# A change to a kernel

A Trainium2 kernel in raw Bass. Each change is traced through the code before it is run; then its result is given, and at the end why.

## The inputs

From the reference program:

~~~python
kernel_name = 'mk_vit_tower_d4_tok_img768_r4_21cdc2'
~~~

The reference program's inputs, by name, type and shape:

~~~text
x: float32 [64, 3, 96, 96]
L0_tok_W: float32 [192, 768]
L0_tok_b: float32 [192]
L0_tok_class_token: float32 [1, 192]
L0_tok_pos_embedding: float32 [37, 192]
L0_attn_w_qkv: float32 [576, 192]
L0_attn_w_proj: float32 [192, 192]
L0_attn_b_proj: float32 [192]
L0_ffn_gate_w: float32 [8, 192]
L0_ffn_gate_b: float32 [8]
L0_ffn_W1: float32 [8, 192, 192]
L0_ffn_B1: float32 [8, 192]
L0_ffn_W3: float32 [8, 192, 192]
L0_ffn_B3: float32 [8, 192]
L0_ffn_W2: float32 [8, 96, 192]
L0_ffn_B2: float32 [8, 192]
L0_ffn_Ws1: float32 [192, 192]
L0_ffn_Bs1: float32 [192]
L0_ffn_Ws3: float32 [192, 192]
L0_ffn_Bs3: float32 [192]
L0_ffn_Ws2: float32 [96, 192]
L0_ffn_Bs2: float32 [192]
L1_attn_ln_w: float32 [192]
L1_attn_ln_b: float32 [192]
L1_attn_wq: float32 [192, 768]
L1_attn_bq: float32 [768]
L1_attn_wk: float32 [192, 768]
L1_attn_bk: float32 [768]
L1_attn_wv: float32 [192, 768]
L1_attn_bv: float32 [768]
L1_attn_wo: float32 [768, 192]
L1_attn_bo: float32 [192]
L1_ffn_ln1_w: float32 [192]
L1_ffn_ln2_w: float32 [192]
L1_ffn_c_attn_w: float32 [576, 192]
L1_ffn_c_proj_w: float32 [192, 192]
L1_ffn_w_g: float32 [8, 192]
L1_ffn_c_fc: float32 [8, 192, 768]
L1_ffn_c_proj_e: float32 [8, 768, 192]
L2_attn_w_qk: float32 [384, 192]
L2_attn_w_v: float32 [192, 192]
L2_attn_w_proj: float32 [192, 192]
L2_attn_b_proj: float32 [192]
L2_attn_w_pos: float32 [16, 3]
L2_attn_b_pos: float32 [16]
L2_attn_gating: float32 [16]
L2_ffn_scale: float32 [192]
L2_ffn_gate_w: float32 [16, 192]
L2_ffn_gate_b: float32 [16]
L2_ffn_w1: float32 [16, 192, 384]
L2_ffn_b1: float32 [16, 384]
L2_ffn_w2: float32 [16, 192, 192]
L2_ffn_b2: float32 [16, 192]
L3_attn_ln_w: float32 [192]
L3_attn_w_comp: float32 [192, 128]
L3_attn_w_qkv: float32 [128, 576]
L3_attn_w_reso: float32 [128, 48]
L3_attn_qn_w: float32 [16]
L3_attn_kn_w: float32 [16]
L3_attn_w_outgate: float32 [128, 192]
L3_attn_head_decay: float32 [12]
L3_attn_temperature: float32 [1]
L3_attn_w_proj: float32 [192, 192]
L3_attn_memn_w: float32 [192]
L3_attn_ffn_ln_w: float32 [192]
L3_attn_w1: float32 [192, 512]
L3_attn_w2: float32 [192, 512]
L3_attn_w3: float32 [512, 192]
L3_ffn_w_fc: float32 [192, 6144]
L3_ffn_w_proj: float32 [6144, 192]
L3_ffn_w_gate: float32 [192, 8]
~~~

## The kernel

This version passes the check below. Parts that the changes do not touch are left out, as marked.

~~~python
from contextlib import ExitStack
import numpy as np
import concourse.bass as bass
from concourse import mybir
F32 = mybir.dt.float32
F32R = mybir.dt.float32r
ALU = mybir.AluOpType
ACT = mybir.ActivationFunctionType
AX = mybir.AxisListType
C = 192
CK = 96
NTOK = 37
IMGS = 3
T = IMGS * NTOK
BATCH = 64
NT = 22
NP = NT * T
WAYS = 4
UB = 474
NB = 5
DIAG = NTOK + T
BIG = 1.0e30
# ... lines 23 to 28 stand in the diff
    for group in text.split():
        names = group.split("|")
# ... lines 31 to 39 left out
def ln_steps(g):
    return f"{g}_stats {g}_aggr {g}_log {g}_rstd {g}_norm "
def rms_steps(g):
    return f"{g}_sq {g}_log {g}_rstd {g}_norm "
def turn_steps(g):
    return f"{g}_tr {g}_cp "
# ... lines 46 to 48 left out
def topk_steps(g):
    return f"{g}_top {g}_keys {g}_repl {g}_mask "
def over(ap, shape):
    return ap.broadcast_to(shape)
# ... lines 53 to 56 left out
    for step in stages:
# ... lines 58 to 65 left out
        step = next(stages, None)
# ... lines 67 to 80 left out
def norm_vector(dve, go, done, B, g, src, dst):
# ... lines 82 to 90 left out
    for c in done:
        go(c, f"{g}_norm")
        dve.tensor_scalar(dst[c], src[c], B[c]["mv"][:, 0:1], B[c]["rstd"][:, 1:2],
                          ALU.subtract, ALU.mult).then_inc(done[c], 1)
# ... lines 95 to 129 left out
def turn_scalar(act, go, done, g, ps, bank, dst, scale=None, bias=None):
    yield f"{g}_cp"
    for c in done:
        go(c, f"{g}_cp")
        if scale is None:
            act.copy(dst[c][:, :, :].rearrange("p o t -> p (o t)"), ps[c][0:CK, bank, 0:2 * T]).then_inc(done[c], 1)
# ... lines 136 to 172 left out
def softmax_vector(dve, go, done, B, S, scale, bias, H):
# ... lines 174 to 191 left out
    for c in done:
        go(c, "sm_sub")
        dve.tensor_tensor(B[c]["P"][:, 0:H, :], B[c]["P"][:, 0:H, :],
                          over(B[c]["hmax"][:, 0:H].unsqueeze(2), [T, H, NTOK]), ALU.subtract).then_inc(done[c], 1)
# ... lines 196 to 227 left out
def probs_copy(copy, go, done, B, ps, step, b, h0):
    yield step
    for c in done:
        go(c, step)
        copy(B[c]["pT"][0:T, h0:h0 + 4, :].rearrange("p h n -> p (h n)"), ps[c][0:T, b, 0:4 * T]).then_inc(done[c], 1)
# ... lines 233 to 245 left out
def topk_vector(dve, go, done, B, g, vals, keys, k, E, mask):
    yield f"{g}_top"
    for c in done:
        go(c, f"{g}_top", B[c]["passed"])
# ... lines 250 to 255 left out
    for c in done:
        go(c, f"{g}_repl", B[c]["passed"])
# ... lines 258 to 262 left out
def vit_tower(nc, d, out):
    root = ExitStack()
    def sb(ctx, name, shape):
        return ctx.enter_context(nc.sbuf_tensor(name, shape, F32))
    def sem(name):
        return root.enter_context(nc.semaphore(name))
    with root:
        K = {}
        resident = load_list(root, sb, d, K, COMMON)
        K["tok_add"] = sb(root, "tok_add", [T, C])
# ... lines 273 to 280 stand in the diff
        ident = K["ident"]
        layer_weights = ExitStack()
        resident += load_list(layer_weights, sb, d, K, LAYER_WEIGHTS[0])
        resident_loaded = sem("resident_loaded")
        with nc.Block() as block:
# ... lines 286 to 289 left out
            @block.vector
            def _(dve):
# ... lines 292 to 297 stand in the diff
                   eps5=eps5, eps6=eps6, m10=m10, ident=ident, sem=sem, sb=sb)
        with layer_weights:
# ... lines 300 to 319 left out
def start_loads(sp, loads, loaded):
    for tile, src in loads:
        idx = tuple(slice(None) for _ in src.shape)
# ... lines 323 to 326 left out
    B = []
    for c in range(WAYS):
        one = {n: sb(ctx, f"L{layer}t{c}_{n}", s) for n, s in {**small, **shapes}.items()}
        B.append(one)
    ps = [ctx.enter_context(nc.psum_tensor(f"L{layer}ps{c}", [128, 2, 512], F32)) for c in range(WAYS)]
# ... lines 332 to 334 left out
    return dict(P=[T, H, NTOK], px=[T, H, T], pT=[128, H, T], kT=[CK, 2, T],
                qx=[CK, 2, IMGS * DIAG], V=[T, C])
# ... lines 337 to 342 left out
def take_experts_back(eng, kind, go, done, B, ps, h_all, yT_all, ident, tile_of):
    if kind == "pool":
        yield "y_cp"
        for c in done:
            go(c, "y_cp")
            eng.tensor_copy(B[c]["xT"][:, :, :], yT_all[:, :, bass.ds(tile_of(c) * T, T)]).then_inc(done[c], 1)
    if kind == "tensor":
        yield "y_tr"
        for c in done:
            go(c, "y_tr")
            for o in range(2):
                mm = eng.transpose(ps[c][0:T, 0, o * CK:(o + 1) * CK], B[c]["xT"][:, o, :], ident[0:CK, 0:CK])
            mm.then_inc(done[c], 1)
    if kind == "vector":
        yield "y_add"
        for c in done:
            go(c, "y_add")
            eng.tensor_tensor(B[c]["hcur"][:, :], ps[c][0:T, 0, 0:C],
                              h_all[:, bass.ds(tile_of(c), 1), :].rearrange("p a c -> p (a c)"),
                              ALU.add).then_inc(done[c], 1)
def width_product(pe, go, done, step, ps, bank, lhsT, rhs, N, at=0):
# ... lines 364 to 369 left out
def store_tile(pool, go, done, B, h_all, xT_all, tile_of, src):
    yield "h_st"
    for c in done:
        go(c, "h_st")
        pool.tensor_copy(h_all[:, bass.ds(tile_of(c), 1), :].rearrange("p a c -> p (a c)"),
                         B[c][src][:, :]).then_inc(done[c], 1)
def store_xT(pool, go, done, B, xT_all, tile_of):
    yield "x_st"
    for c in done:
# ... lines 379 to 392 stand in the diff
SINK = 7
ITERS = 10
def layer0_tokens(nc, d, K, h_all, xT_all, yT_all, combT, eps5, m10, ident, sem, sb, **_):
    H, D, HG, E = 12, 16, 6, 8
    S = steps("embed hcur " + ln_steps("n0") + turn_steps("f0") + "qv q_cp v_cp|q_sq q_ss q_floor q_log q_nrm q_add "
# ... lines 398 to 404 stand in the diff
    zeroed, passed = sem("l0_zeroed"), sem("l0_passed")
    with ExitStack() as ctx:
        shapes = attention_shapes(H, D)
        shapes.update(patch=[128, 6, T], q=[T, H, D], vb=[T, H, NTOK], kv=[T, H, NTOK], small=[T, 8, 12],
                      MX=[12, IMGS, NTOK], MI=[12, 4], rmT=[12, T], lg=[T, 8], gs=[T, 12], gm=[T, 4], sv=[T, 16],
                      keys2=[T, 8], keys8=[T, 8], mask=[T, 8], comb=[T, 16], p=[T, 8], s=[T, 8])
        B, ps = tile_buffers(ctx, nc, sb, 0, shapes)
        share(B, H)
        for b in B:
            b["passed"] = passed
# ... lines 415 to 419 left out
        with nc.Block() as block:
            @block.sync
            def _(sp):
# ... lines 423 to 425 left out
                def fetch(i, done):
                    for c in done:
                        sp.wait_ge(done[c], i * N - (N - S["embed"] - 2))
                        sp.dma_start(B[c]["patch"][:, :, :].rearrange("p k t -> p (k t)"),
                                     d["patches"][bass.ds(WAYS * i + c, 1), :, :].rearrange("a p x -> (a p) x")
# ... lines 431 to 435 left out
            def _(dve):
                for c in done:
# ... lines 438 to 442 left out
                    ins = dve.memset(B[c]["comb"][:, 8:16], 1.0)
                ins.then_inc(zeroed, 1)
                dve.wait_ge(zeroed, 1)
                for c in done:
                    dve.sem_inc(done[c], 1)
                def turn(i, done):
                    def go(c, step, passed=None):
# ... lines 450 to 455 stand in the diff
                        dve.tensor_tensor(HC[c], ps[c][0:T, 0, 0:C], K["tok_add"][:, :], ALU.add).then_inc(done[c], 1)
                    yield from norm_vector(dve, go, done, B, "n0", HC, X)
# ... lines 458 to 604 left out
                    yield "g_s"
                    for c in done:
                        go(c, "g_s")
                        dve.tensor_tensor(B[c]["s"][:, :], B[c]["p"][:, :], K["l0_gate_b"][:, :], ALU.add
                                          ).then_inc(done[c], 1)
                    yield "g_gs"
                    for c in done:
                        go(c, "g_gs")
                        pair = B[c]["s"][:, :].rearrange("p (g e) -> p g e", e=2)
                        dve.tensor_tensor(B[c]["gs"][:, 0:4], pair[:, :, 0], pair[:, :, 1], ALU.add).then_inc(done[c], 1)
                    yield from topk_vector(dve, go, done, B, "gg", "gs", "keys2", 2, 4, [b["gm"][:, :] for b in B])
                    yield "g_pen"
                    for c in done:
                        go(c, "g_pen")
                        dve.tensor_scalar(B[c]["gm"][:, :], B[c]["gm"][:, :], BIG, -BIG, ALU.mult, ALU.add
                                          ).then_inc(done[c], 1)
                    yield "g_sm"
                    for c in done:
                        go(c, "g_sm")
                        dve.tensor_tensor(B[c]["sv"][:, 0:8].rearrange("p (g e) -> p g e", e=2),
                                          B[c]["s"][:, :].rearrange("p (g e) -> p g e", e=2),
                                          over(B[c]["gm"][:, :].unsqueeze(2), [T, 4, 2]), ALU.add).then_inc(done[c], 1)
                    yield from topk_vector(dve, go, done, B, "ge", "sv", "keys8", 2, 8, [b["mask"][:, :] for b in B])
                    yield "g_w"
                    for c in done:
# ... lines 630 to 635 stand in the diff
            @block.scalar
            def _(act):
                act.preload_act_table_set(EXP_LN)
                def turn(i, done):
                    def go(c, step):
                        act.wait_ge(done[c], i * N + (S[step] + 1))
                    def tile_of(c):
                        return WAYS * i + c
# ... lines 644 to 646 left out
                    for c in done:
                        go(c, "q_cp")
                        act.copy(flat[c], ps[c][0:T, 0, 0:C]).then_inc(done[c], 1)
                        go(c, "v_cp")
                        act.copy(B[c]["V"][:, :], ps[c][0:T, 0, C:2 * C]).then_inc(done[c], 1)
# ... lines 652 to 698 left out
                    def go(c, step):
                        pool.wait_ge(done[c], i * N + (S[step] + 1))
                    def tile_of(c):
                        return WAYS * i + c
# ... lines 703 to 718 left out
                    def go(c, step):
                        pe.wait_ge(done[c], i * N + (S[step] + 1))
                    def tile_of(c):
                        return WAYS * i + c
# ... lines 723 to 752 left out
                    yield from turn_tensor(pe, go, done, "f1", X, ps, 0, ident)
# ... lines 754 to 766 left out
def rounded(ap):
    return ap.bitcast(F32R)
def split_product(pe, out_, w, x, start, stop):
    (wh, wl), (xh, xl) = w, x
    pe.matmul(out_, rounded(wh), rounded(xh), start=start, stop=False)
    pe.matmul(out_, rounded(wh), rounded(xl), start=False, stop=False)
    return pe.matmul(out_, rounded(wl), rounded(xh), start=False, stop=stop)
class ExpertPhase:
    def __init__(self, ctx, layer, E, w1_cols, w2_rows, w2_tiles, ahead, nc, d, xT_all, yT_all, combT, sem, sb, ident):
        nm = f"l{layer}e_"
        self.E, self.ahead, self.ident, self.yT_all = E, ahead, ident, yT_all
# ... lines 778 to 786 left out
        self.passed = sem(nm + "passed")
        self.raw1 = sb(ctx, nm + "raw1", [CK, 2, w1_cols])
# ... lines 789 to 795 stand in the diff
        sp.dma_start(self.raw1[:, :, :].rearrange("p k m -> p (k m)"),
                     self.w1_d[e, :, :].rearrange("a p x -> (a p) x")).then_inc(self.raw_loaded, 16)
        sp.dma_start(self.raw2[:, :, :].rearrange("p k m -> p (k m)"),
                     self.w2_d[e, :, :].rearrange("a p x -> (a p) x")).then_inc(self.raw_loaded, 16)
    def sync_program(self, sp):
        self.fetch(sp, slice(0, 1))
        start_loads(sp, self.ahead, self.ahead_loaded)
        with sp.Fori(1, self.E) as e:
            sp.wait_ge(self.weights_ready, e)
            self.fetch(sp, bass.ds(e, 1))
# ... lines 806 to 821 stand in the diff
                pool.memset(self.yT_all[:, :, :], 0.0).then_inc(self.cleared, 1)
        with pool.Fori(1, self.E // 2) as q:
            for s in (0, 1):
                pool.wait_ge(self.out_done, 2 * NB * q + (NB * s - NB + 1))
                self.split_weights(pool, s, bass.ds(2 * q + s, 1), 2 * q + s)
        if self.E % 2:
            pool.wait_ge(self.out_done, NB * (self.E - 2) + 1)
            self.split_weights(pool, 0, slice(self.E - 1, self.E), self.E - 1)
    def high_tokens(self, act):
        for b in range(NB):
            cols = slice(b * UB, (b + 1) * UB)
            act.copy(rounded(self.x[0][:, :, cols]), self.xT_all[:, :, cols]).then_inc(self.x_high, 1)
    def low_tokens(self, dve):
        for b in range(NB):
            cols = slice(b * UB, (b + 1) * UB)
            dve.wait_ge(self.x_high, b + 1)
# ... lines 838 to 844 stand in the diff
        return [w[:, m, o * CK:(o + 1) * CK] for w in self.w2[s]]
    def x_parts(self, k, cols):
        return [x[:, k, cols] for x in self.x]
def experts_gelu(layer, func, ahead, nc, d, K, xT_all, yT_all, combT, sem, sb, ident, **_):
    E, M = 8, 6
    nm = f"l{layer}e_"
# ... lines 851 to 858 left out
    with ExitStack() as ctx:
        phase = ExpertPhase(ctx, layer, E, 128 * M, 128, M, ahead, nc, d, xT_all, yT_all, combT, sem, sb, ident)
        out_done = phase.out_done
        hidden = sb(ctx, nm + "hidden", [128, 2, UB])
        act_out = [sb(ctx, nm + f"act_out_{part}", [128, M, UB]) for part in ("high", "low")]
        spread = sb(ctx, nm + "spread", [CK, UB])
        part = sb(ctx, nm + "part", [CK, 2, UB])
# ... lines 866 to 868 left out
        with nc.Block() as block:
# ... lines 870 to 876 left out
            def _(pe):
                pe.sem_inc(out_done, 1)
                pe.wait_ge(phase.x_split, NB)
                with pe.Fori(0, E // 2) as q:
                    for s in (0, 1):
                        pe.wait_ge(phase.weights_ready, 2 * q + (s + 1))
                        pe.sem_inc(phase.passed, 1)
                        with pe.Fori(0, NB) as b:
                            n = 2 * NB * q + b + s * NB
                            cols = bass.ds(b * UB, UB)
                            pe.wait_ge(spread_copied, n + 1)
                            phase.spread_products(pe, s, psS[0:CK, 0:UB], cols).then_inc(spread_done, 1)
# ... lines 889 to 904 left out
            def _(act):
                act.preload_act_table_set(GELU[func])
                phase.high_tokens(act)
                act.sem_inc(hidden_read, 3)
                act.sem_inc(spread_copied, 1)
                with act.Fori(0, E) as e:
                    with act.Fori(0, NB) as b:
# ... lines 912 to 914 left out
                        act.copy(spread[:, :], psS[0:CK, 0:UB]).then_inc(spread_copied, 1)
# ... lines 916 to 920 left out
            def _(dve):
                phase.low_tokens(dve)
                dve.sem_inc(hidden_split, 2)
                dve.sem_inc(out_read, 1)
                dve.sem_inc(summed, 1)
                dve.wait_ge(phase.cleared, 1)
                with dve.Fori(0, E) as e:
                    with dve.Fori(0, NB) as b:
# ... lines 929 to 931 left out
                        for m in range(M):
                            dve.wait_ge(hidden_read, M * n + (m + 4))
                            dve.tensor_copy(rounded(act_out[0][:, m, :]), hidden[:, m % 2, :]).then_inc(hidden_high, 1)
                            dve.wait_ge(hidden_high, M * n + (m + 1))
                            dve.tensor_tensor(rounded(act_out[1][:, m, :]), hidden[:, m % 2, :], act_out[0][:, m, :],
                                              ALU.subtract).then_inc(hidden_split, 1)
# ... lines 938 to 940 left out
                        dve.tensor_tensor(part[:, :, :], psY[0:CK, :, 0:UB],
                                          over(spread[:, :].unsqueeze(1), [CK, 2, UB]), ALU.mult).then_inc(out_read, 1)
                        dve.wait_ge(out_read, n + 2)
                        dve.tensor_tensor(y, y, part[:, :, :], ALU.add).then_inc(summed, 1)
                dve.wait_ge(summed, E * NB + 1)
def experts_swiglu(layer, E, ahead, nc, d, K, xT_all, yT_all, combT, sem, sb, ident, **_):
# ... lines 947 to 950 left out
    nm = f"l{layer}e_"
# ... lines 952 to 967 left out
    with ExitStack() as ctx:
        phase = ExpertPhase(ctx, layer, E, W1N, CK, A, ahead, nc, d, xT_all, yT_all, combT, sem, sb, ident)
# ... lines 970 to 980 left out
        part = sb(ctx, nm + "part", [CK, 2, UB])
# ... lines 982 to 990 left out
        with nc.Block() as block:
# ... lines 992 to 1013 left out
            def second_products(pe, n, s, cols):
                pe.wait_ge(spread_copied, n + 1)
                phase.spread_products(pe, s, psS[0:CK, 0:UB], cols).then_inc(spread_done, 1)
# ... lines 1017 to 1023 left out
            def expert_products(pe, e, s, last):
# ... lines 1025 to 1027 left out
                if not last:
                    pe.wait_ge(phase.weights_ready, e + 2)
                    pe.sem_inc(phase.passed, 1)
# ... lines 1031 to 1033 left out
            def _(pe):
                pe.sem_inc(out_done, 1)
# ... lines 1036 to 1051 left out
            def scalar_second(act, n):
# ... lines 1053 to 1056 left out
                for a in range(A):
                    act.wait_ge(glu_ready, A * n + (a + 1 + A))
                    act.wait_ge(out_done, n + 1)
                    act.copy(rounded(glu_parts[0][:, a, :]), glu[:, a, :]).then_inc(glu_high, 1)
            def scalar_spread(act, n):
                act.wait_ge(spread_done, n + 1)
                act.wait_ge(out_read, n + 1)
                act.copy(spread[:, :], psS[0:CK, 0:UB]).then_inc(spread_copied, 1)
# ... lines 1065 to 1071 left out
            def _(act):
                phase.high_tokens(act)
                act.sem_inc(spread_copied, 1)
                if gated:
                    act.sem_inc(third_ready, 1)
# ... lines 1077 to 1096 left out
            def vector_first(dve, n, s, first_block=False):
# ... lines 1098 to 1111 left out
                for a in range(A):
# ... lines 1113 to 1119 left out
                    dve.sem_inc(gate_ready, 1)
            def vector_second(dve, n):
# ... lines 1122 to 1130 left out
                for a in range(A):
                    dve.wait_ge(glu_high, A * n + (a + 1))
                    dve.tensor_tensor(rounded(glu_parts[1][:, a, :]), glu[:, a, :], glu_parts[0][:, a, :],
                                      ALU.subtract).then_inc(glu_split, 1)
            def vector_sum(dve, n, s, cols):
# ... lines 1136 to 1144 left out
                dve.tensor_tensor(y, y, part[:, :, :], ALU.add).then_inc(summed, 1)
            def vector_bias(dve, e, s, first_expert=False):
# ... lines 1147 to 1151 left out
                dve.sem_inc(phase.passed, 1)
            @block.vector
            def _(dve):
                phase.low_tokens(dve)
                dve.sem_inc(hidden_read, A)
                dve.sem_inc(glu_ready, A)
                dve.sem_inc(glu_split, A)
                for started in (out_read, summed):
                    dve.sem_inc(started, 1)
# ... lines 1161 to 1165 left out
                def expert(e, s, last):
                    with dve.Fori(0, NB - 1) as b:
                        vector_first(dve, NB * e + b + 1, s)
                        vector_second(dve, NB * e + b + 1)
                        vector_sum(dve, NB * e + b, s, bass.ds(b * UB, UB))
# ... lines 1171 to 1174 left out
                    vector_sum(dve, NB * e + (NB - 1), s, slice((NB - 1) * UB, NB * UB))
# ... lines 1176 to 1181 left out
def capacity_limit(nc, xT_all, yT_all, combT, maskT, sem, sb, **_):
    scanned, kept, cleared = sem("cap_scanned"), sem("cap_kept"), sem("cap_cleared")
    with ExitStack() as ctx:
        count = sb(ctx, "cap_count", [8, NP])
        ones = sb(ctx, "cap_ones", [8, NP])
        with nc.Block() as block:
            @block.vector
            def _(dve):
                dve.memset(ones[:, :], 1.0).then_inc(scanned, 1)
                dve.wait_ge(scanned, 1)
# ... lines 1192 to 1200 stand in the diff
    yield "o"
    for c in done:
        go(c, "o")
        dve.tensor_tensor(per_head(B[c]["o"][:, :], D), per_head(ps[c][0:T, 0, 0:C], D),
                          over(B[c]["hinv"][:, 0:H].unsqueeze(2), [T, H, D]), ALU.mult).then_inc(done[c], 1)
def add2(dve, go, done, step, out_, a, b):
    yield step
    for c in done:
        go(c, step)
        dve.tensor_tensor(out_[c], a[c], b[c], ALU.add).then_inc(done[c], 1)
def router_vector(dve, go, done, B, ps, E, k, gate_b):
# ... lines 1212 to 1218 left out
    yield from topk_vector(dve, go, done, B, "ge", "sv", "keys", k, E, [b["mask"][:, 0:E] for b in B])
    yield "g_sub"
    for c in done:
        go(c, "g_sub")
        dve.tensor_scalar(B[c]["lg"][:, 0:E], B[c]["sv"][:, 0:E], B[c]["max8"][:, 0:1], None, ALU.subtract
                          ).then_inc(done[c], 1)
    yield "g_w"
    for c in done:
        go(c, "g_w")
# ... lines 1228 to 1237 left out
    for c in done:
        go(c, "g_n")
        dve.tensor_scalar(B[c]["comb"][:, 0:E], B[c]["lg"][:, 0:E], B[c]["mv"][:, 1:2], None, ALU.mult
# ... lines 1241 to 1246 left out
ROUTER = "g_cp " + topk_steps("ge") + "g_sub g_exp g_w g_sum g_rc g_n c_tr "
ROUTER_SHAPES = dict(sv=[T, 24], keys=[T, 8], mask=[T, 16], lg=[T, 16], comb=[T, 16])
def layer1_tokens(nc, d, K, h_all, xT_all, yT_all, combT, maskT, eps5, ident, sem, sb, **_):
    H, E, HP, DA = 12, 8, 6, 64
# ... lines 1251 to 1253 left out
        "av", "a.av")
    S = steps("y_cp y_tr y_add " + ln_steps("n0") + ln_steps("n1") + turn_steps("f0") +
# ... lines 1256 to 1262 stand in the diff
    with ExitStack() as ctx:
        shapes = attention_shapes(H, D)
        shapes.update(ROUTER_SHAPES)
        shapes.update(blocks=[128, 2 * H * T], wide=[128, H * DA + HP * T])
        del shapes["px"], shapes["pT"], shapes["V"]
        B, ps = tile_buffers(ctx, nc, sb, 1, shapes)
        for b in B:
# ... lines 1270 to 1275 left out
            b["passed"] = passed
# ... lines 1277 to 1284 left out
        with nc.Block() as block:
            @block.vector
            def _(dve):
# ... lines 1288 to 1293 left out
                for c in done:
                    dve.sem_inc(done[c], 1)
                def turn(i, done, half):
                    def go(c, step, passed=None):
                        dve.wait_ge(done[c], i * N + (S[step] + 1))
                        if passed is not None:
                            dve.sem_inc(passed, 1)
                    def ga(c, step, passed=None):
                        go(c, "a." + step, passed)
                    def tile_of(c):
                        return WAYS * i + c
                    if half == 0:
# ... lines 1306 to 1309 left out
                        for c in done:
                            go(c, "wk_cp")
                            for r in (0, 1):
                                rows = slice(r * DA, (r + 1) * DA)
# ... lines 1314 to 1332 left out
                    else:
                        yield "a.o"
                        for c in done:
                            ga(c, "o")
                            for b, h0, h1 in ((0, 0, 8), (1, 8, 12)):
                                ins = dve.tensor_tensor(per_head(B[c]["wo"][:, h0 * DA:h1 * DA], DA),
                                                        per_head(ps[c][0:T, b, 0:(h1 - h0) * DA], DA),
                                                        over(B[c]["hinv"][:, h0:h1].unsqueeze(2), [T, h1 - h0, DA]),
# ... lines 1341 to 1357 left out
                        for c in done:
                            go(c, "o")
                            dve.tensor_tensor(per_head(O[c], D), per_head(ps[c][0:T, 0, 0:C], D),
                                              over(B[c]["hinv"][:, 0:H].unsqueeze(2), [T, H, D]), ALU.mult
                                              ).then_inc(done[c], 1)
                        yield from add2(dve, go, done, "x2", X, X, [p[0:T, 0, 0:C] for p in ps])
# ... lines 1364 to 1369 stand in the diff
                act.preload_act_table_set(EXP_LN)
                act.wait_ge(zeroed, 1)
                def turn(i, done, half):
                    def go(c, step):
                        act.wait_ge(done[c], i * N + (S[step] + 1))
                    def ga(c, step):
                        go(c, "a." + step)
                    def tile_of(c):
                        return WAYS * i + c
                    if half == 0:
# ... lines 1380 to 1392 left out
                        yield from wide(probs_copy(act.copy, ga, done, B, ps, "pc0", 0, 0))
                        yield from wide(probs_copy(act.copy, ga, done, B, ps, "pc2", 0, 8))
                    else:
                        yield "a.o_cp"
                        for c in done:
                            ga(c, "o_cp")
                            act.copy(B[c]["woT"][:, 0:4, :].rearrange("p f t -> p (f t)"), ps[c][:, 0, 0:4 * T])
                            act.copy(B[c]["woT"][:, 4:6, :].rearrange("p f t -> p (f t)"), ps[c][:, 1, 0:2 * T]
# ... lines 1401 to 1406 left out
                        for c in done:
                            go(c, "v_cp")
                            act.copy(B[c]["wV"][:, 0:C], ps[c][0:T, 0, 256:256 + C]).then_inc(done[c], 1)
                        yield from softmax_scalar(act, go, done, B, H)
                        yield from probs_copy(act.copy, go, done, B, ps, "pc0", 0, 0)
                        yield from probs_copy(act.copy, go, done, B, ps, "pc2", 0, 8)
                        yield from turn_scalar(act, go, done, "fo", ps, 1, oT)
                        yield from norm_scalar(act, go, done, B, "n4", eps5[0:T, :])
                        yield from turn_scalar(act, go, done, "f4", ps, 0, xT, K["l1_ln2_w"])
                        yield from router_scalar(act, go, done, B, E)
                        yield from weights_out(act, "scalar", go, done, B, ps, combT, ident, tile_of, E)
# ... lines 1418 to 1424 stand in the diff
                def turn(i, done, half):
                    def go(c, step):
                        pool.wait_ge(done[c], i * N + (S[step] + 1))
                    def ga(c, step):
                        go(c, "a." + step)
                    def tile_of(c):
                        return WAYS * i + c
                    if half == 0:
                        yield from take_experts_back(pool, "pool", go, done, B, ps, h_all, yT_all, ident, tile_of)
                        yield "w_zero"
                        for c in done:
                            go(c, "w_zero")
                            pool.sem_inc(passed, 1)
# ... lines 1438 to 1447 left out
            def _(pe):
                def turn(i, done, half):
                    def go(c, step):
                        pe.wait_ge(done[c], i * N + (S[step] + 1))
                    def ga(c, step):
                        go(c, "a." + step)
                    def tile_of(c):
                        return WAYS * i + c
# ... lines 1456 to 1487 left out
                    else:
# ... lines 1489 to 1509 left out
                        yield from turn_tensor(pe, go, done, "f4", X, ps, 0, ident)
                        yield from width_product(pe, go, done, "gt", ps, 1, xT, K["l1_gate_w"], E)
                        yield from weights_out(pe, "tensor", go, done, B, ps, combT, ident, tile_of, E)
                        yield "m_tr"
                        for c in done:
                            go(c, "m_tr")
# ... lines 1516 to 1525 left out
        mm.then_inc(done[c], 1)
def layer2_tokens(nc, d, K, h_all, xT_all, yT_all, combT, eps5, ident, sem, sb, **_):
# ... lines 1528 to 1534 stand in the diff
    with ExitStack() as ctx:
        shapes = attention_shapes(H, D)
        shapes.update(ROUTER_SHAPES)
        B, ps = tile_buffers(ctx, nc, sb, 2, shapes)
# ... lines 1539 to 1541 left out
        for b in B:
            b["passed"] = passed
# ... lines 1544 to 1552 left out
        with nc.Block() as block:
            @block.vector
            def _(dve):
# ... lines 1556 to 1561 left out
                dve.tensor_tensor(pos[:, :, :], over(K["rel"][:, 0, :].unsqueeze(1), shape),
                                  over(K["l2_wpos"][:, 0, :].unsqueeze(2), shape), ALU.mult).then_inc(setup, 1)
                n = 1
                for q in (1, 2):
                    dve.wait_ge(setup, n)
                    dve.tensor_tensor(tmp[:, :, :], over(K["rel"][:, q, :].unsqueeze(1), shape),
                                      over(K["l2_wpos"][:, q, :].unsqueeze(2), shape), ALU.mult).then_inc(setup, 1)
# ... lines 1569 to 1595 left out
                for c in done:
                    dve.sem_inc(done[c], 1)
                def turn(i, done, half):
                    def go(c, step, passed=None):
                        dve.wait_ge(done[c], i * N + (S[step] + 1))
                        if passed is not None:
                            dve.sem_inc(passed, 1)
                    def tile_of(c):
                        return WAYS * i + c
                    if half == 0:
# ... lines 1606 to 1621 left out
                        for c in done:
                            go(c, "mix_a")
                            dve.tensor_tensor(B[c]["P"][:, :, :], B[c]["P"][:, :, :],
                                              over(B[c]["hmax"][:, 0:H].unsqueeze(2), shape), ALU.mult).then_inc(done[c], 1)
# ... lines 1626 to 1639 left out
                    else:
# ... lines 1641 to 1645 left out
                        yield from add2(dve, go, done, "h2", HC, HC, [K["l2_bproj"][:, :]] * WAYS)
                        yield from norm_vector(dve, go, done, B, "n1", HC, X)
# ... lines 1648 to 1653 stand in the diff
                act.preload_act_table_set(EXP_LN)
                act.wait_ge(setup, 8)
                act.activation(pos[:, :, :], pos[:, :, :], ACT.Exp).then_inc(setup, 1)
                act.activation(hs[:, 2, :], K["l2_gating"][:, :], ACT.Exp, scale=-1.0).then_inc(setup, 1)
                def turn(i, done, half):
                    def go(c, step):
                        act.wait_ge(done[c], i * N + (S[step] + 1))
                    def tile_of(c):
                        return WAYS * i + c
                    if half == 0:
# ... lines 1664 to 1667 left out
                        for c in done:
                            go(c, "v_cp")
                            act.copy(B[c]["V"][:, :], ps[c][0:T, 0, 256:256 + C]).then_inc(done[c], 1)
                        yield from softmax_scalar(act, go, done, B, H)
                    else:
                        yield from probs_copy(act.copy, go, done, B, ps, "pc0", 0, 0)
                        yield from probs_copy(act.copy, go, done, B, ps, "pc2", 0, 8)
                        yield from turn_scalar(act, go, done, "fo", ps, 1, oT)
                        yield from norm_scalar(act, go, done, B, "n1", eps5[0:T, :])
                        yield from rms_scalar(act, go, done, B, "r1", X, eps5[0:T, :])
                        yield from turn_scalar(act, go, done, "f1", ps, 0, xT, K["l2_scale"])
                        yield from router_scalar(act, go, done, B, E)
                        yield from weights_out(act, "scalar", go, done, B, ps, combT, ident, tile_of, E)
# ... lines 1681 to 1684 left out
                    def go(c, step):
                        pool.wait_ge(done[c], i * N + (S[step] + 1))
                    def tile_of(c):
                        return WAYS * i + c
# ... lines 1689 to 1697 left out
            def _(pe):
                def turn(i, done, half):
                    def go(c, step):
                        pe.wait_ge(done[c], i * N + (S[step] + 1))
                    def tile_of(c):
                        return WAYS * i + c
# ... lines 1704 to 1709 left out
                    else:
# ... lines 1711 to 1713 left out
                        yield from turn_tensor(pe, go, done, "f1", X, ps, 0, ident)
                        yield from width_product(pe, go, done, "gt", ps, 1, xT, K["l2_gate_w"], E)
                        yield from weights_out(pe, "tensor", go, done, B, ps, combT, ident, tile_of, E)
                two_at_once(pe, turn, S, "px0", done)
def layer3_tokens(nc, d, K, h_all, xT_all, yT_all, combT, eps5, eps6, ident, sem, sb, **_):
    H, D, HG, E, DV = 12, 16, 6, 8, 17
    HID = 4
    S = steps("y_cp y_tr y_add " + ln_steps("n0") + rms_steps("r1") + turn_steps("f1") +
              "lat lat_act big big_cp qk_sq qk_ss qk_log qk_rs qk_n qk_w r_cos|r_sin r_add e_min e_exp e_max "
# ... lines 1723 to 1729 stand in the diff
    with ExitStack() as ctx:
        shapes = attention_shapes(H, D)
        shapes.update(ROUTER_SHAPES)
        shapes.update(latT=[128, T], big=[T, 816], rA=[T, 2 * H, D], rB=[T, 2 * H, D], sg=[T, H, 4],
                      pm=[T, 4, H], Vx=[T, H, DV], qs=[T, 3, 2 * H])
        B, ps = tile_buffers(ctx, nc, sb, 3, shapes)
# ... lines 1736 to 1740 left out
        for b in B:
            b["passed"] = passed
# ... lines 1743 to 1751 left out
        with nc.Block() as block:
            @block.vector
            def _(dve):
# ... lines 1755 to 1780 left out
                for c in done:
                    dve.sem_inc(done[c], 1)
                def turn(i, done, half):
                    def go(c, step, passed=None):
                        dve.wait_ge(done[c], i * N + (S[step] + 1))
                        if passed is not None:
                            dve.sem_inc(passed, 1)
                    def tile_of(c):
                        return WAYS * i + c
# ... lines 1790 to 1901 left out
                    else:
# ... lines 1903 to 1933 left out
                        for c in done:
                            go(c, "o")
                            dve.tensor_tensor(per_head(O[c], D), AV[c][:, :, 0:D],
                                              over(B[c]["hsum"][:, 0:H].unsqueeze(2), [T, H, D]), ALU.mult
# ... lines 1938 to 1944 left out
                        yield from add2(dve, go, done, "h3", HC, HC, X)
# ... lines 1946 to 1949 left out
                            ff = B[c]["ff"][:, :, :].rearrange("p f t -> p (f t)")
                            dve.tensor_tensor(ff, ff, ps[c][:, 1, 0:HID * T], ALU.mult).then_inc(done[c], 1)
# ... lines 1952 to 1957 stand in the diff
                act.preload_act_table_set(EXP_LN)
                act.activation(hs[:, 0, :], K["l3_hd"][:, :], ACT.Exp, scale=-1.0).then_inc(setup, 1)
# ... lines 1960 to 1964 left out
                def table(step):
                    if step in ("lat_act", "p_cos", "og", "ff_s"):
                        want = SILU_SIN
                    elif step.endswith(("_log", "_rstd")) or step in ("qk_rs", "e_exp", "p_sig", "p_sig2", "g_exp"):
# ... lines 1969 to 1974 left out
                def turn(i, done, half):
                    def go(c, step):
                        table(step)
                        act.wait_ge(done[c], i * N + (S[step] + 1))
                    def tile_of(c):
                        return WAYS * i + c
                    if half == 0:
                        yield from norm_scalar(act, go, done, B, "n0", eps5[0:T, :])
                        yield from rms_scalar(act, go, done, B, "r1", X, eps6[0:T, :])
# ... lines 1984 to 2048 left out
                    def go(c, step):
                        pool.wait_ge(done[c], i * N + (S[step] + 1))
                    def tile_of(c):
                        return WAYS * i + c
# ... lines 2053 to 2073 left out
                    def go(c, step):
                        pe.wait_ge(done[c], i * N + (S[step] + 1))
                    def tile_of(c):
                        return WAYS * i + c
                    if half == 0:
                        yield from take_experts_back(pe, "tensor", go, done, B, ps, h_all, yT_all, ident, tile_of)
                        yield from turn_tensor(pe, go, done, "f1", O, ps, 0, ident)
# ... lines 2081 to 2125 left out
                        yield from turn_tensor(pe, go, done, "f4", X, ps, 0, ident)
# ... lines 2127 to 2129 left out
def last_tokens(nc, out, h_all, yT_all, ident, sem, sb, **_):
    S = steps("y_cp y_tr y_add")
    N = S["end"]
    done = {c: sem(f"out_tile{c}_steps") for c in range(WAYS)}
    stored = [sem(f"out_stored{c}") for c in range(WAYS)]
    with ExitStack() as ctx:
        B, ps = tile_buffers(ctx, nc, sb, 4, {})
        with nc.Block() as block:
# ... lines 2138 to 2154 left out
            def _(dve):
                for c in done:
                    dve.sem_inc(done[c], 1)
# ... lines 2158 to 2166 left out
            def _(sp):
                for c in done:
                    sp.sem_inc(stored[c], 1)
# ... lines 2170 to 2189 left out
def shape_constants():
# ... lines 2191 to 2201 left out
    row = np.arange(CK)
# ... lines 2203 to 2219 left out
def lay_out(a):
    def kxm(w, rows):
        return w.reshape(w.shape[0] // rows, rows, w.shape[1]).transpose(1, 0, 2)
    def rows(v):
# ... lines 2224 to 2311 left out
~~~

## The check

Each version is built for the chip and then run in the instruction-level simulator with its race detector on. The run must end, and the outputs must be finite and agree with the reference within bounds. A version can fail by a data race, a semaphore race, a deadlock, NaN or inf, wrong values, a read of memory that it has not written, or a refusal by the build. The simulator fills memory that was never written with NaN and refuses most reads of bytes that still belong to an earlier tile.

## Change 1, to the kernel above

~~~diff
--- before.py
+++ after.py
@@ -23,6 +23,7 @@
 PAD = -3.0e38
 MARK = 3.0e38
 ALPHA, LIMIT = 1.702, 7.0
+LOW = 32
 CAP = 592
 def steps(text):
     out, n = {}, 0
@@ -273,8 +274,8 @@
         h_all = sb(root, "h_all", [T, NT, C])
         xT_all = sb(root, "xT_all", [CK, 2, NP])
         yT_all = sb(root, "yT_all", [CK, 2, NP])
-        combT = sb(root, "combT", [40, NP])
-        maskT = combT[32:40, :]
+        combT = sb(root, "combT", [72, NP])
+        maskT = combT[64:72, :]
         eps5 = sb(root, "eps5", [128, 1])
         eps6 = sb(root, "eps6", [128, 1])
         m10 = sb(root, "m10", [128, 1])
@@ -292,6 +293,7 @@
                 dve.memset(eps5[:, :], 1e-5)
                 dve.memset(eps6[:, :], 1e-6)
                 dve.memset(m10[:, :], -10.0)
+                dve.memset(combT[:, :], 0.0)
                 dve.wait_ge(resident_loaded, 16 * len(resident))
                 dve.tensor_tensor(K["tok_add"][:, :], K["tok_base"][:, :], K["tok_pos"][:, :], ALU.add)
         env = dict(nc=nc, d=d, out=out, K=K, h_all=h_all, xT_all=xT_all, yT_all=yT_all, combT=combT, maskT=maskT,
@@ -379,14 +381,18 @@
         go(c, "x_st")
         pool.tensor_copy(xT_all[:, :, bass.ds(tile_of(c) * T, T)], B[c]["xT"][:, :, :]).then_inc(done[c], 1)
 def weights_out(eng, kind, go, done, B, ps, combT, ident, tile_of, E):
-    yield "c_tr"
-    for c in done:
+    step = dict(tensor="c_tr", scalar="c_st", vector="c_low")[kind]
+    yield step
+    for c in done:
+        go(c, step)
         if kind == "tensor":
-            go(c, "c_tr")
-            eng.transpose(ps[c][0:E, 0, 0:T], B[c]["comb"][:, 0:E], ident[0:T, 0:T]).then_inc(done[c], 1)
+            ins = eng.transpose(ps[c][0:E, 0, 0:T], B[c]["comb"][:, 0:E], ident[0:T, 0:T])
+        elif kind == "scalar":
+            ins = eng.copy(rounded(combT[0:E, bass.ds(tile_of(c) * T, T)]), ps[c][0:E, 0, 0:T])
         else:
-            go(c, "c_st")
-            eng.copy(combT[0:E, bass.ds(tile_of(c) * T, T)], ps[c][0:E, 0, 0:T]).then_inc(done[c], 1)
+            ins = eng.tensor_tensor(rounded(combT[LOW:LOW + E, bass.ds(tile_of(c) * T, T)]), ps[c][0:E, 0, 0:T],
+                                    combT[0:E, bass.ds(tile_of(c) * T, T)], ALU.subtract)
+        ins.then_inc(done[c], 1)
 EXP_LN = "natural_log_exp_and_others"
 SILU_SIN = "silu_and_others"
 GELU = {ACT.Gelu: "gelu_and_others", ACT.Gelu_apprx_tanh: "gelu_apprx_tanh_and_others"}
@@ -398,7 +404,7 @@
               "q_rc q_n q_tr q_dg k_cp kx0|kx1 S K_exp|v_one K_off it:%d " % (SINK * ITERS) +
               "T1 T2 rm rm_tr im ix ix_mm ir T3 T4 sm_exp sm_sum sm_inv " + SPREAD + "o " + turn_steps("fo") +
               "proj h1 h2 h_st|" + ln_steps("n1") + turn_steps("f1") + "x_st|gt g_cp g_mx g_sub g_exp g_sum g_rc "
-              "g_p g_s g_gs " + topk_steps("gg") + "g_pen g_sm " + topk_steps("ge") + "g_w c_tr c_st")
+              "g_p g_s g_gs " + topk_steps("gg") + "g_pen g_sm " + topk_steps("ge") + "g_w c_tr c_st c_low")
     N = S["end"]
     done = {c: sem(f"l0_tile{c}_steps") for c in range(WAYS)}
     patch_loaded = [sem(f"l0_patch_loaded{c}") for c in range(WAYS)]
@@ -450,6 +456,8 @@
                         dve.wait_ge(done[c], i * N + (S[step] + 1))
                         if passed is not None:
                             dve.sem_inc(passed, 1)
+                    def tile_of(c):
+                        return WAYS * i + c
                     yield "hcur"
                     for c in done:
                         go(c, "hcur")
@@ -630,6 +638,7 @@
                         go(c, "g_w")
                         dve.tensor_tensor(B[c]["comb"][:, 0:8], B[c]["p"][:, :], B[c]["mask"][:, :], ALU.mult
                                           ).then_inc(done[c], 1)
+                    yield from weights_out(dve, "vector", go, done, B, ps, combT, ident, tile_of, E + 1)
                 with dve.Fori(0, NT // WAYS) as i:
                     run(turn(i, done))
                 run(turn(NT // WAYS, first_tiles(done)))
@@ -789,7 +798,9 @@
         self.raw2 = sb(ctx, nm + "raw2", [w2_rows, w2_tiles, C])
         self.w1 = [[sb(ctx, nm + f"w1_{s}{part}", [CK, 2, w1_cols]) for part in ("high", "low")] for s in (0, 1)]
         self.w2 = [[sb(ctx, nm + f"w2_{s}{part}", [w2_rows, w2_tiles, C]) for part in ("high", "low")] for s in (0, 1)]
-        self.select = [sb(ctx, nm + f"select{s}", [E, CK]) for s in (0, 1)]
+        self.select = [sb(ctx, nm + f"select{s}", [LOW + E, CK]) for s in (0, 1)]
+        self.blank = sem(nm + "blank")
+        self.chosen = sem(nm + "chosen")
         self.xT_all, self.combT = xT_all, combT
         self.x = [sb(ctx, nm + f"x_{part}_part", [CK, 2, NP]) for part in ("high", "low")]
     def fetch(self, sp, e):
@@ -806,16 +817,23 @@
         if self.ahead:
             sp.wait_ge(self.ahead_loaded, 16 * len(self.ahead))
     def split_weights(self, pool, s, e, n):
+        for m, row in enumerate((0, LOW)):
+            pool.sem_inc(self.passed, 1)
+            pool.tensor_copy(rounded(self.select[s][row:row + self.E, :]), over(self.ident[0:self.E, e], [self.E, CK])
+                             ).then_inc(self.chosen, 1)
+            pool.wait_ge(self.chosen, 2 * n + (m + 1))
         pool.wait_ge(self.raw_loaded, 32 * n + 32)
         pool.sem_inc(self.passed, 1)
         pool.tensor_copy(rounded(self.w1[s][0][:, :, :]), self.raw1[:, :, :])
         pool.tensor_copy(rounded(self.w2[s][0][:, :, :]), self.raw2[:, :, :]).then_inc(self.high_ready, 1)
-        pool.tensor_copy(self.select[s][:, :], over(self.ident[0:self.E, e], [self.E, CK]))
         pool.wait_ge(self.high_ready, n + 1)
         pool.tensor_tensor(rounded(self.w1[s][1][:, :, :]), self.raw1[:, :, :], self.w1[s][0][:, :, :], ALU.subtract)
         pool.tensor_tensor(rounded(self.w2[s][1][:, :, :]), self.raw2[:, :, :], self.w2[s][0][:, :, :], ALU.subtract
                            ).then_inc(self.weights_ready, 1)
     def pool_program(self, pool):
+        for s in (0, 1):
+            pool.memset(self.select[s][:, :], 0.0).then_inc(self.blank, 1)
+        pool.wait_ge(self.blank, 2)
         for s in (0, 1):
             self.split_weights(pool, s, slice(s, s + 1), s)
             if s == 0:
@@ -838,7 +856,8 @@
             dve.tensor_tensor(rounded(self.x[1][:, :, cols]), self.xT_all[:, :, cols], self.x[0][:, :, cols],
                               ALU.subtract).then_inc(self.x_split, 1)
     def spread_products(self, pe, s, out_, cols):
-        return pe.matmul(out_, self.select[s][:, :], self.combT[0:self.E, cols], start=True, stop=True)
+        rows = slice(0, LOW + self.E)
+        return pe.matmul(out_, rounded(self.select[s][:, :]), rounded(self.combT[rows, cols]), start=True, stop=True)
     def w1_parts(self, s, k, lo, hi):
         return [w[:, k, lo:hi] for w in self.w1[s]]
     def w2_parts(self, s, m, o):
@@ -1192,9 +1211,10 @@
                 dve.tensor_tensor_scan(count[:, :], ones[:, :], maskT[:, :], 0.0, ALU.mult, ALU.add
                                        ).then_inc(scanned, 1)
                 dve.wait_ge(scanned, 2)
-                dve.scalar_tensor_tensor(combT[0:8, :], count[:, :], CAP + 0.5, combT[0:8, :], ALU.is_lt, ALU.mult
-                                         ).then_inc(kept, 1)
-                dve.wait_ge(kept, 1)
+                for part in (0, LOW):
+                    dve.scalar_tensor_tensor(rounded(combT[part:part + 8, :]), count[:, :], CAP + 0.5,
+                                             combT[part:part + 8, :], ALU.is_lt, ALU.mult).then_inc(kept, 1)
+                dve.wait_ge(kept, 2)
 def per_head(ap, D):
     return ap.rearrange("p (h d) -> p h d", d=D)
 def normed_output(dve, go, done, B, ps, H, D):
@@ -1256,7 +1276,7 @@
               "w_zero|wide_q wq_cp wide_k wk_cp a.S " + first + "a.o a.o_tr a.o_cp wide_out h1 h2 " +
               ln_steps("n2") + ln_steps("n3") + turn_steps("f3") + "qkT v q_dg|k_cp v_cp|kx0|kx1 S " + MAIN + "o " +
               turn_steps("fo") + "proj x2 h3 h_st|" + ln_steps("n4") + turn_steps("f4") + "x_st|gt " + ROUTER +
-              "c_st m_tr m_st")
+              "c_st c_low|m_tr m_st")
     N = S["end"]
     done = {c: sem(f"l1_tile{c}_steps") for c in range(WAYS)}
     zeroed, passed = sem("l1_zeroed"), sem("l1_passed")
@@ -1364,6 +1384,7 @@
                         yield from add2(dve, go, done, "h3", HC, HC, X)
                         yield from norm_vector(dve, go, done, B, "n4", X, X)
                         yield from router_vector(dve, go, done, B, ps, E, 2, None)
+                        yield from weights_out(dve, "vector", go, done, B, ps, combT, ident, tile_of, E)
                 two_at_once(dve, turn, S, "a.o", done)
             @block.scalar
             def _(act):
@@ -1418,7 +1439,7 @@
                         yield "m_st"
                         for c in done:
                             go(c, "m_st")
-                            act.copy(maskT[:, bass.ds(tile_of(c) * T, T)], ps[c][0:E, 1, 0:T]).then_inc(done[c], 1)
+                            act.copy(rounded(maskT[:, bass.ds(tile_of(c) * T, T)]), ps[c][0:E, 1, 0:T]).then_inc(done[c], 1)
                 two_at_once(act, turn, S, "a.o", done)
             @block.gpsimd
             def _(pool):
@@ -1528,7 +1549,7 @@
     H, D, HG, E = 16, 12, 8, 16
     S = steps("y_cp y_tr y_add " + ln_steps("n0") + turn_steps("f0") + "qkT v q_dg|k_cp v_cp|kx0|kx1 S " + SOFTMAX +
               "mix_f mix_a mix_b m_sum m_inv " + SPREAD16 + "o " + turn_steps("fo") + "proj h1 h2 " + ln_steps("n1") +
-              "h3 h_st|" + rms_steps("r1") + turn_steps("f1") + "x_st|gt " + ROUTER + "c_st")
+              "h3 h_st|" + rms_steps("r1") + turn_steps("f1") + "x_st|gt " + ROUTER + "c_st c_low")
     N = S["end"]
     done = {c: sem(f"l2_tile{c}_steps") for c in range(WAYS)}
     zeroed, setup, passed = sem("l2_zeroed"), sem("l2_setup"), sem("l2_passed")
@@ -1648,6 +1669,7 @@
                         yield from add2(dve, go, done, "h3", HC, HC, X)
                         yield from rms_vector(dve, go, done, B, "r1", X, X)
                         yield from router_vector(dve, go, done, B, ps, E, 4, K["l2_gate_b"])
+                        yield from weights_out(dve, "vector", go, done, B, ps, combT, ident, tile_of, E)
                 two_at_once(dve, turn, S, "px0", done)
             @block.scalar
             def _(act):
@@ -1723,7 +1745,7 @@
               "q_tr q_dg|k_cp p_sig p_one p_inv p_amp p_ph p_abs p_cos p_mul p_tmp p_sig2 p_one2 p_inv2 p_lin p_clip p_dec v_x "
               "kx0|kx1 S P_m " + SPREAD + "d_s d_m d_r d_f o " + rms_steps("r2") + turn_steps("fo") +
               "proj og ao x2 h3 " + rms_steps("r3") + turn_steps("f3") + "ff1 ff_s ff_m ff2 h4 h_st " +
-              ln_steps("n4") + turn_steps("f4") + "x_st|gt " + ROUTER + "c_st")
+              ln_steps("n4") + turn_steps("f4") + "x_st|gt " + ROUTER + "c_st c_low")
     N = S["end"]
     done = {c: sem(f"l3_tile{c}_steps") for c in range(WAYS)}
     zeroed, setup, passed = sem("l3_zeroed"), sem("l3_setup"), sem("l3_passed")
@@ -1952,6 +1974,7 @@
                         yield from add2(dve, go, done, "h4", HC, HC, [p[0:T, 0, 0:C] for p in ps])
                         yield from norm_vector(dve, go, done, B, "n4", HC, X)
                         yield from router_vector(dve, go, done, B, ps, E, 2, None)
+                        yield from weights_out(dve, "vector", go, done, B, ps, combT, ident, tile_of, E)
                 two_at_once(dve, turn, S, "kx0", done)
             @block.scalar
             def _(act):
~~~

### Trace

1. Hunks, in order.
 - `LOW = 32` is added. `combT` becomes `[72, NP]`, and `maskT` moves from rows 32:40 to 64:72.
 - Setup: `dve.memset(combT[:, :], 0.0)`.
 - `weights_out`: a third kind, "vector", step `c_low`, writing `combT[32:32+E]`. The scalar write becomes rounded.
 - Layer 0: step list, `tile_of` on the vector engine, and a `c_low` call with `E + 1`.
 - `ExpertPhase`: `select` becomes `[LOW + E, CK]`; semaphores `blank` and `chosen`; `split_weights` copies select twice, first; `pool_program` zeroes both selects.
 - `spread_products`: one F32R matmul over `LOW + E` rows.
 - Capacity: two masked multiplies, `kept` reaches 2.
 - Layers 1 to 3: `c_low` in the step lists and vector programs; a rounded `maskT` write in layer 1.

2. Space. `combT` still takes 2442 × 4 = 9768 bytes per partition and `select` 96 × 4 = 384. A tile reserves its bytes on all partitions, so no growth. The two semaphores per expert phase come from `root`, so they add up over the layers, eight if there are four phases. The whole count is not printed, so the margin cannot be formed.

3. Is every row the wide matmul reads written? For E = 8 the rows are 0:40. High rows 0:8 come from `c_st`, low rows 32:40 from `c_low`, and 8:32 from the setup memset, or from an earlier layer. Layer 0 passes `E + 1` = 9, so rows 32:41, and layer 2 has E = 16, so rows 32:48. Mask rows 64:72 never overlap these. Stale rows are finite and meet zero rows of `select`, which is memset to 0.0 over all `LOW + E` rows, then written on rows 0:E and 32:32+E. Zero times finite is zero; no NaN enters.
 The layer 0 calls on the scalar and tensor engines are left out. `comb[:, 8:16]` is set to 1.0, which fits nine rows there.

4. Is the setup memset ordered before layer 0's writes? It has no increment. It stands in the same Block as the memsets of `eps5` and `m10`, which other engines read in later Blocks, and layer 0's copies to `combT` also sit in a later Block. The Block boundary carries it as it carries `eps5`. Within the setup Block no instruction touches `combT` again.

5. `c_low` in order. For tile c: PE does `c_tr` into bank 0; the scalar engine does `c_st`; the vector engine waits `done[c]` at `i * N + (S["c_low"] + 1)`, a count that needs `c_st`'s increment. It then reads PSUM bank 0 and `combT[0:E]`, and writes rows 32 up. The read of the rounded high part is ordered by that wait. The operands hold one PSUM input and one SBUF input, both starting at partition 0, and the output starts at 32, a quadrant start, in SBUF. The Trainium skill allows VectorE at most one tensor input from PSUM; this has one.
 Next trip: N grew by one through `S["end"]`, so the first step of trip i+1 waits for `c_low` too. Trips 0 to 4 plus tail i = 5 give tiles 20 and 21 for c = 0, 1; `tile_of` is now defined on the vector program of layer 0.

6. Layer 1 has `c_st c_low|m_tr m_st`. Can the pair collide? `m_st` reads `ps[c][0:E, 1, 0:T]`, so `m_tr` fills bank 1, while `c_low` reads bank 0: different banks. Both wait on one value and each increments once, as with `kx0|kx1`; `m_st` must wait for both. The lines of `steps` that count a group are left out, but groups of this form are already used. `m_st` writes rows 64:72, apart from 32:40.

7. Capacity. `scalar_tensor_tensor` on part 32 takes `count` from partition 0 and `combT` from partition 32: two SBUF inputs in different quadrants. The skill states that the compiler back end refuses such start partitions for this op and for `tensor_tensor_scan`. Does that refuse the build here? The scan before it already pairs `ones` at partition 0 with the old `maskT` at 32, and that version passed; so this check's build does not apply the refusal to an op on the same list. The hang needs a later vector instruction with no wait. The order is scan, `wait_ge(scanned, 2)`, part 0 (both inputs in quadrant 0), part 32, `wait_ge(kept, 2)`. The only instruction of the hazardous kind in the new pair is last, and a wait follows it. The scan, now quadrants 0 and 2, is also followed by its wait. The two parts touch disjoint rows. Values: keep is 0 or 1, so the products stay exactly representable in the rounded form.

8. Pool program. Two memsets raise `blank` to 2, and the wait precedes the copies. For n = 0, `chosen` goes 1, 2 with waits 1, 2; n = 1: 3, 4; a middle trip n = 4: 9, 10; last, E = 9, n = 8: 17, 18. Each wait is met only by the one copy just issued. The second copy writes 32:32+E from `ident[0:E]`: at most 16 partitions from a quadrant start. The skill warns that consecutive Pool instructions do not synchronise cores; here `blank` and `chosen` waits separate writes to the same tile, and `ident` is constant.

9. Could a select copy overwrite a tile still being read? It was moved ahead of the `raw_loaded` wait, but `out_done` still comes first: q = 1, s = 0 waits 5 × 2 − 5 + 1 = 6, that is the initial 1 plus five blocks of expert 0. PE's spread product for those blocks precedes their outputs; PE matmuls complete in program order. The swiglu increments of `out_done` are left out. `weights_ready` is raised after both `chosen` waits, so PE sees the finished select.

10. The matmul: stationary `[40, 96]`, moving `[40, 474]`, both F32R, both starting at partition 0; output 474 fp32, 1896 bytes, inside one bank, `start=True`. Rounded slices with `bass.ds` columns already feed `x`. Sum: 1 × high + 1 × low, close to the fp32 weight.

11. Rounded producers: high, low, select and mask writes all go through `rounded`; only the zero memsets are plain F32. Would a builder check on F32R inputs object to them? Zero is unchanged by rounding, so values are safe; the Trainium skill does not say whether such a check looks at memsets. This remains an open risk.

12. Weighing: no race, lost wait or unwritten byte follows from the printed lines. The riskiest new access is the 40-row read of `combT`, closed by `dve.memset(combT[:, :], 0.0)` with the zeroed `select`. A build refusal over the plain memsets, or over the quadrant pairing of step 7, is what is left. The forecast is that the version passes.

Verdict before the run: it passes the check (chance of passing: 73 in 100).

### Result

The version passed the check.

## Why change 1 passed

A near version failed with a data race:

~~~text
RaceCondition: Serialization hazard (Pool instruction with Q7 core 2 writing SBUF partitions 32-47 then Pool instruction with Q7 core 0 writing SBUF partitions 32-47): the earlier instruction is Pool instruction #431 and engine Pool is only synchronized with Pool instructions through #429 when the current instruction issues; two Q7 cores both reading, or both writing, the same 16 SBUF partitions at the same time can corrupt data and hang the Pool engine (seen on trn2 hardware). Make the Pool engine wait for the earlier instruction's completion before it issues the current one.
Earlier instruction:
[cut]
~~~

From that version to this one:

~~~diff
--- before.py
+++ after.py
@@ -801,4 +801,5 @@
         self.select = [sb(ctx, nm + f"select{s}", [LOW + E, CK]) for s in (0, 1)]
         self.blank = sem(nm + "blank")
+        self.chosen = sem(nm + "chosen")
         self.xT_all, self.combT = xT_all, combT
         self.x = [sb(ctx, nm + f"x_{part}_part", [CK, 2, NP]) for part in ("high", "low")]
@@ -817,10 +818,13 @@
             sp.wait_ge(self.ahead_loaded, 16 * len(self.ahead))
     def split_weights(self, pool, s, e, n):
+        for m, row in enumerate((0, LOW)):
+            pool.sem_inc(self.passed, 1)
+            pool.tensor_copy(rounded(self.select[s][row:row + self.E, :]), over(self.ident[0:self.E, e], [self.E, CK])
+                             ).then_inc(self.chosen, 1)
+            pool.wait_ge(self.chosen, 2 * n + (m + 1))
         pool.wait_ge(self.raw_loaded, 32 * n + 32)
         pool.sem_inc(self.passed, 1)
         pool.tensor_copy(rounded(self.w1[s][0][:, :, :]), self.raw1[:, :, :])
         pool.tensor_copy(rounded(self.w2[s][0][:, :, :]), self.raw2[:, :, :]).then_inc(self.high_ready, 1)
-        pool.tensor_copy(rounded(self.select[s][0:self.E, :]), over(self.ident[0:self.E, e], [self.E, CK]))
-        pool.tensor_copy(rounded(self.select[s][LOW:LOW + self.E, :]), over(self.ident[0:self.E, e], [self.E, CK]))
         pool.wait_ge(self.high_ready, n + 1)
         pool.tensor_tensor(rounded(self.w1[s][1][:, :, :]), self.raw1[:, :, :], self.w1[s][0][:, :, :], ALU.subtract)
~~~

The easiest place to break was the copy to `self.select[s][row:row + self.E, :]` at row `LOW`. By the settled rule, which agrees with the message, Q7 cores count from an operand's start partition. That copy starts at 32, so core 0 writes partitions 32-47; in a start-0 write over `CK` = 96 partitions, core 2 writes them. The message gives the deciding rule: two cores both writing the same 16 partitions need a wait for the earlier instruction's completion. Sharing a tile is not required.

In the near version the `LOW` copy came after the `w1` and `w2` high copies, and the wait on `high_ready` came only after it. The message's core 2 then core 0 is likely one of those start-0 copies followed by the `LOW` copy; the cut message does not name the tiles.

Here `pool.wait_ge(self.chosen, 2 * n + (m + 1))` holds both sides. With m = 0, the row-0 copy finishes before the `LOW` copy issues; each core works in order, so the preceding call's start-0 subtractions are finished too. With m = 1, the `LOW` copy finishes before the `w1` copy. Waiting on `blank` covers the initial memsets.

The trace in hindsight. Step 8 came closest: it cited unsynchronised Pool cores and counted `chosen` correctly (1, 2; 9, 10; 17, 18). It justified the waits only by "writes to the same tile", true but incomplete: the fence also matters against `w1` and `w2`, different tiles on the same partitions.

Step 12 is false in "The riskiest new access is the 40-row read of `combT`": it is the `LOW` copy, closed by the `chosen` waits.

The result settles, for this check, the doubts over plain zero memsets feeding F32R, the quadrant pairing of step 7 and the semaphore count; the pairing on a chip was not run. Steps 3, 6 and 9 rested partly on left-out lines.

To carry over. When a Pool write starts at a partition other than 0, map cores from its start and check Pool neighbours before and after, other tiles included, for another core writing the same 16 partitions. Require a completion wait or an explicit drain on each side where there is one.
